# A change to a kernel

A Trainium2 kernel in raw Bass. Each change is traced through the code before it is run; then its result is given, and at the end why.

## The inputs

From the reference program:

~~~python
kernel_name = 'mk_adaln_ffn_d4_seqx_r8_621cd3'
~~~

The reference program's inputs, by name, type and shape:

~~~text
x: float32 [4, 256, 256]
fside_BxSxS_0: float32 [4, 256, 256]
cond_512: float32 [4, 64]
L0_cond_w: float32 [256]
L0_cond_u: float32 [256]
L0_ffn_gate_weight: float32 [128, 256]
L0_ffn_gate_up_proj: float32 [48, 192, 256]
L0_ffn_down_proj: float32 [48, 256, 96]
L0_ffn_old_to_new: int32 [128]
L1_cond_w: float32 [256]
L1_cond_u: float32 [256]
L1_ffn_router_w: float32 [8, 256]
L1_ffn_wg: float32 [8, 256, 176]
L1_ffn_wu: float32 [8, 256, 176]
L1_ffn_wd: float32 [8, 176, 256]
L1_ffn_sg: float32 [256, 352]
L1_ffn_su: float32 [256, 352]
L1_ffn_sd: float32 [352, 256]
L2_cond_w: float32 [256]
L2_cond_u: float32 [256]
L2_ffn_gate_w: float32 [14, 256]
L2_ffn_cls_w: float32 [14, 256]
L2_ffn_extra_scale: float32 [14]
L2_ffn_extra_bias: float32 [14]
L2_ffn_wg: float32 [14, 176, 256]
L2_ffn_wu: float32 [14, 176, 256]
L2_ffn_wd: float32 [14, 256, 176]
L2_ffn_sg: float32 [352, 256]
L2_ffn_su: float32 [352, 256]
L2_ffn_sd: float32 [256, 352]
L3_cond_w: float32 [256]
L3_cond_u: float32 [256]
L3_ffn_gate_weight: float32 [16, 256]
L3_ffn_fc_up_blocks_scale: float32 [16, 16, 128]
L3_ffn_fc_up_global_scale: float32 [1]
L3_ffn_fc_down_blocks_scale: float32 [16, 8, 256]
L3_ffn_fc_down_global_scale: float32 [1]
L3_ffn_fc_up_qweights: int32 [16, 256, 128]
L3_ffn_fc_down_qweights: int32 [16, 128, 256]
~~~

## The kernel

This version passes the check below. Parts that the changes do not touch are left out, as marked.

~~~python
from contextlib import ExitStack
import concourse.bass as bass
from concourse import mybir
P = 128
NB, NT, C = 4, 256, 256
TOK = NB * NT
KT = C // P
HALF = TOK // 2
TT = TOK // P
TH = TT // 2
NL = 4
TD = 64
UNITS = KT * NB
E0, KEPT, CAP, I0 = 128, 48, 96, 96
E1, I1, SH1 = 8, 176, 352
E2, I2, SH2 = 14, 176, 352
# ... lines 17 to 19 left out
CH = [CH0, -(-(E1 * I1 + SH1) // P), (E2 * I2 + SH2) // P]
EG, AG, BG = 4, 32, 3
assert EG * AG == P and AG * BG == CAP and EG * I0 == BG * P
NGR = KEPT // EG
# ... lines 24 to 27 left out
NE = [0, E1, E2, E3]
# ... lines 29 to 31 left out
KG = [0, 2 * (E1 + 1), 2 * (E2 + 1), 2 * E3]
# ... lines 33 to 35 left out
GW = [E0, E1, 2 * E2, E3]
# ... lines 37 to 41 left out
RC = E2 * I2
RBASE = [0, RC - E1 * I1, 0]
EARLY = RBASE[1] // P
Q0 = [0, UNITS + NGR, UNITS + NGR + 5]
QN = [0, 5, 7]
SHQ = [0]
for _l, _n in ((1, E1 * I1), (2, E2 * I2)):
    SHQ.append(SHQ[-1] + (_n + SH1 - 1) // P - _n // P + 1 + len(SHW))
assert Q0[2] + QN[2] == NL * UNITS and 4 * QN[1] <= BK[1] and 4 * QN[2] <= BK[2]
MAGIC = 12582912.0
assert I1 == I2 and SH1 == SH2 and TT * max(GW[1:]) <= 224
F32, F32R, BF16, I32 = mybir.dt.float32, mybir.dt.float32r, mybir.dt.bfloat16, mybir.dt.int32
U16 = mybir.dt.uint16
ALU = mybir.AluOpType
ACT = mybir.ActivationFunctionType
AX = mybir.AxisListType.X
def wait(eng, sem, value):
    if not isinstance(value, int) or value > 0:
        eng.wait_ge(sem, value)
def unpacked(layer, b):
    e = 2 * (b // 4) + b % 4 + 2 * QN[1] * (layer - 1)
    return e if layer < 3 and b % 4 < 2 and b < 4 * QN[layer] and e < E3 else None
def build(nc, xT, fT, cond, wu, o2n_row, o2n_col, gwT, rconst, gscale, wglu, wq, s_up, s_down, sel3,
          ident, tri, iota, out):
    with ExitStack() as ctx:
        def sb(name, shape, dt=F32):
            return ctx.enter_context(nc.sbuf_tensor(name, shape, dt))
        def sem(name):
            return ctx.enter_context(nc.semaphore(name))
        x = sb("x", [P, KT, TOK])
        cnd = sb("cnd", [P, KT, TOK])
        R = sb("R", [P, NL * UNITS, NT])
        fs = sb("fs", [P, UNITS, NT])
        ek = sb("ek", [P, UNITS, NT])
        ekv = sb("ekv", [P, UNITS, NT])
        fwd = sb("fwd", [P, 2, 2, NT])
        bwd = sb("bwd", [P, 2, 2, NT])
        dif = sb("dif", [P, 2, 2, NT])
        te = sb("te", [P, NB, TD])
        tfs = sb("tfs", [P, NB])
        tf = sb("tf", [P, NB])
        tdec = sb("tdec", [P, NB])
        wus = sb("wus", [P, NL, 2, KT])
        wexp = sb("wexp", [P, NL, KT])
        decay = sb("decay", [P, NL * UNITS])
        oscale = sb("oscale", [P, NL * UNITS])
        gws = sb("gws", [P, KT, sum(GW)])
        v8 = sb("v8", [P, TT, 8])
        r8 = sb("r8", [P, 4, TT])
        iota_s = sb("iota_s", [P, E0])
        iota16 = sb("iota16", [P, P], BF16)
        tri16 = sb("tri16", [P, P], BF16)
# ... lines 94 to 99 stand in the diff
        wsd = sb("wsd", [P, len(SHW), C])
        rcs = sb("rcs", [P, 2, E2])
        gsc = sb("gsc", [P, 2])
        ident_s = sb("ident_s", [P, P])
        minus_s = sb("minus_s", [P, P])
        with ExitStack() as layer0:
            def sb0(name, shape, dt=F32):
                return layer0.enter_context(nc.sbuf_tensor(name, shape, dt))
            wup = sb0("wup", [P, 2, 2 * KT, BG * P])
            wdn = sb0("wdn", [I0, 2, EG, C])
            xg = sb0("xg", [P, XG, C])
            xT_g = sb0("xT_g", [P, 2, KT, EG, CAP])
            a0 = sb0("a0", [I0, 2, 2, CAP])
            hT = sb0("hT", [I0, 2, EG, CAP])
            iota_tok = sb0("iota_tok", [P, TOK])
            L = sb0("L", [P, NCH, NV])
            seen = sb0("seen", [P, NCH])
            tokf = sb0("tokf", [P, NCH])
            idx = sb0("idx", [P, NCH], I32)
            gate0 = sb0("gate0", [P, NCH])
            with ExitStack() as routing:
                def sbr(name, shape, dt=F32):
                    return routing.enter_context(nc.sbuf_tensor(name, shape, dt))
                ctok = sbr("ctok", [P, TT, C])
                tri_s = sbr("tri_s", [P, P])
                o2n_ci = sbr("o2n_ci", [P, 1], I32)
                o2n_c = sbr("o2n_c", [P, 1])
                remap = sbr("remap", [P, KEPT])
                remap16 = sbr("remap16", [P, KEPT], BF16)
                miss = sbr("miss", [P, KEPT])
                gwn = sbr("gwn", [P, C])
                gwp = sbr("gwp", [P, KT, KEPT])
                row = sbr("row", [P, P])
                mask4 = sbr("mask4", [P, EG])
                lg0 = sbr("lg0", [P, TT, KEPT])
                mk0 = sbr("mk0", [P, TT, KEPT])
                ex0 = sbr("ex0", [P, TT, KEPT])
                sel16 = sbr("sel16", [P, TT, KEPT], BF16)
                blk_f = sbr("blk_f", [P, TT, KEPT])
                blk16 = sbr("blk16", [P, TT, KEPT], BF16)
                off16 = sbr("off16", [P, TT, KEPT], BF16)
# ... lines 141 to 155 left out
        with ExitStack() as tables:
# ... lines 157 to 162 left out
            lg = sbt("lg", [P, TT, 3 * E3])
# ... lines 164 to 196 left out
        r_ps = ctx.enter_context(nc.psum_tensor("r_ps", [P, 512], F32))
# ... lines 198 to 204 left out
        logits_ready, lgt, rexp, chosen2, pos2_done = (sem("logits_ready"), sem("lgt"), sem("rexp"),
# ... lines 206 to 220 left out
        y_in, fin_done, wkv_done = [sem("y_in0"), sem("y_in1")], sem("fin_done"), sem("wkv_done")
# ... lines 222 to 226 left out
        dif_ready, scan_ready, num_ready, R_ready = (sem("dif_ready"), sem("scan_ready"),
# ... lines 228 to 250 left out
        def batches(tensor, hf):
            return tensor[:, 0:UNITS, :].rearrange("p (k b) n -> p k (b n)", k=KT
# ... lines 253 to 256 left out
        def unit(tensor, q):
            return tensor[:, bass.ds(q, 1), :].rearrange("p a n -> p (a n)")
        def unit_back(tensor, q):
            return unit(tensor, q)[:, ::-1]
        @block.sync
        def _(sp):
            def load_group(g):
                s = g % 2
                wait(sp, u0_done, 2 * (g - 1))
# ... lines 266 to 269 left out
                wait(sp, d0_done, BG * (g - 1))
# ... lines 271 to 273 left out
            sp.dma_start(batches(fs, 0), fT.rearrange("k p n -> p k n")[:, :, 0:HALF]).then_inc(in_fs[0], 16)
# ... lines 275 to 277 left out
            for dst, src in ((o2n_ci[:, :], o2n_col),
                             (rcs[:, :, :].rearrange("p a n -> p (a n)"),
                              rconst.to_broadcast([P, 2 * E2])),
# ... lines 281 to 283 left out
            sp.dma_start(batches(fs, 1), fT.rearrange("k p n -> p k n")[:, :, HALF:TOK]
# ... lines 285 to 306 left out
            def load_shared(layer):
                first = NE[layer] * I1
                wait(sp, shd_done, NSH * (layer - 1))
# ... lines 310 to 328 left out
            def load_block(layer, b):
                n = B0[layer] + b
                w = n % WB
                wait(sp, bd_done, n - WB + 1)
# ... lines 333 to 343 left out
            def load_q(e):
                s = e % 2
                wait(sp, w3o_ready, e - 1)
# ... lines 347 to 400 left out
        def _(pe):
# ... lines 402 to 424 left out
            def wkv_sums(o):
                q, buf = UNIT0[o], o % 2
                bank = y_ps[:, buf, 1, :]
# ... lines 428 to 430 left out
                wait(pe, R_ready, 3 * (o - 1))
                pe.wait_ge(eukv_ready, o + 1)
                add(num, ident_s, dif[:, buf, 0, :], True, False)
                add(den, ident_s, unit(R, q), False, False)
                pe.wait_ge(scan_ready, o + 1)
                add(num, minus_s, unit(ekv, q), False, False)
                add(den, minus_s, unit(ek, q), False, False)
                add(bank, ident_s, fwd[:, buf, :, :].rearrange("p f n -> p (f n)"), False, False)
                add(bank, ident_s, bwd[:, buf, :, :].rearrange("p f n -> p (f n)"), False, True
# ... lines 440 to 450 left out
            def turn_c(layer, hf):
                wait(pe, ctok_ready, 4 * layer + 2 * hf)
# ... lines 453 to 480 left out
            def turn_x(g, b):
                j = g * BG + b
                pe.wait_ge(xg_in[j % XG], 16 * (j // XG + 1))
                wait(pe, xT_ready, j)
# ... lines 485 to 488 left out
            def up0(g, pair):
# ... lines 490 to 493 left out
                wait(pe, hT_ready, 2 * g + pair)
# ... lines 495 to 503 left out
            def down0(g):
# ... lines 505 to 507 left out
                for b in range(BG):
                    if b == 0:
                        wait(pe, o_lo_ready, BG * g - 1)
                    if b == 2:
                        wait(pe, o_lo_ready, BG * g)
# ... lines 513 to 553 left out
            def shared_gate(layer, k):
# ... lines 555 to 561 left out
                wait(pe, sha_ready, gk_)
# ... lines 563 to 566 left out
            def shared_up(layer, k):
                j, hf = k // 2, k % 2
                gk_, m, tok = NSH * (layer - 1) + k, SHW[k // 2], slice(hf * HALF, (hf + 1) * HALF)
                wait(pe, shh_ready, gk_)
# ... lines 571 to 584 left out
            def block_turn(layer, b):
                n = B0[layer] + b
                pe.wait_ge(xs_in[n % XB], 16 * (n // XB + 1))
                wait(pe, xs_ready, n)
                wait(pe, bht_ready, min(n - 2, B0[layer] + BK[layer]) if b >= 2 else B0[layer])
# ... lines 590 to 593 left out
            def block_up(layer, b, e):
# ... lines 595 to 597 left out
                wait(pe, bh_ready, n - 1)
# ... lines 599 to 615 left out
            def turn_h(layer, b):
# ... lines 617 to 619 left out
                wait(pe, bht_ready, n)
# ... lines 621 to 627 left out
            def block_down(layer, b, e):
# ... lines 629 to 631 left out
                wait(pe, o_ready, n)
# ... lines 633 to 721 left out
                    if b + 2 < BK[layer]:
                        block_turn(layer, b + 2)
                    if b + 1 < BK[layer]:
                        block_up(layer, b + 1, after)
                    turn_h(layer, b)
                    if b:
                        block_down(layer, b - 1, before)
                block_down(layer, BK[layer] - 1, this)
                if shared:
                    for k in range(SHEAD, NSH):
                        shared_gate(layer, k)
                        shared_up(layer, k)
                        if k > SHEAD:
                            shared_down(layer, k - 1)
                    shared_down(layer, NSH - 1)
                for hf in range(2):
                    final(layer, hf)
        @block.scalar
        def _(act):
            def sigmoid_x(layer, hf):
                for m in range(KT):
                    if layer:
                        act.wait_ge(x_ready, 4 * (layer - 1) + 2 * hf + m + 1)
                    elif hf == m == 0:
                        act.wait_ge(in_x, 16)
                    act.activation(blk(cnd, hf, m), blk(x, hf, m), ACT.Sigmoid).then_inc(sig_ready, 1)
            def route_exp(hf):
                act.wait_ge(shifted, hf + 1)
                act.activation(ex0[:, of_half(hf), :], lg0[:, of_half(hf), :], ACT.Exp).then_inc(exp0_ready, 1)
            def route_rows(hf):
                act.wait_ge(chosen0, hf + 1)
                act.activation(V[:, hf, 0, :, :], sel16[:, of_half(hf), :], ACT.Copy, scale=row1[:, 0:1])
                for i in range(TH):
                    ins = act.activation(V[:, hf, 1, i, :], sel16[:, hf * TH + i, :], ACT.Copy,
                                         scale=float(P * (hf * TH + i)))
                ins.then_inc(V_ready, 1)
            def store_c(layer, hf):
                for n in range(TH // 2):
                    act.wait_ge(ctok_turned, 4 * layer + 2 * hf + n + 1)
                    i = hf * TH + 2 * n
# ... lines 762 to 771 stand in the diff
                act.activation(ex[:, :, 0:n], lg[:, :, 0:n], ACT.Exp).then_inc(rexp, 1)
            def shared_silu(layer, k):
                n, m = NSH * (layer - 1) + k, SHW[k // 2]
                act.wait_ge(shg_done, n + 1)
                wait(act, shh_ready, n - 1)
                act.activation(act_sh[0:m, k % 2, :], u_ps[0:m, :], ACT.Silu).then_inc(sha_ready, 1)
            def bank2(n):
                return u_ps if n % 2 == 0 else g_ps[:, 0, :]
            def block_move(layer, b):
                n = B0[layer] + b
                act.wait_ge(xs_turned, n + 1)
                wait(act, bu_done, n - 1)
                act.activation(xT_s[:, n % 2, :, :].rearrange("p k n -> p (k n)"), r_ps[:, 0:KT * P], ACT.Copy
                               ).then_inc(xs_ready, 1)
            def block_act(layer, b):
                n = B0[layer] + b
                act.wait_ge(bu_done, n + 1)
                wait(act, bh_ready, n - 1)
                m, f = (I1, ACT.Silu) if layer < 3 else (I3, ACT.Relu)
                act.activation(a_s[:, n % 2, 0:m], bank2(n)[:, 0:m], f).then_inc(ba_ready, 1)
            def move_h(layer, b):
                n = B0[layer] + b
                act.wait_ge(bt_done, n + 1)
                wait(act, bd_done, n - 1)
                m, k = (IH, 2) if layer < 3 else (P, 1)
                act.activation(hT_s[0:m, n % 2, 0:k, :].rearrange("p h n -> p (h n)"),
                               r_ps[0:m, KT * P:(KT + k) * P], ACT.Copy).then_inc(bht_ready, 1)
            def block_out(layer, b):
                n = B0[layer] + b
                act.wait_ge(bd_done, n + 1)
                wait(act, y_out[n % OB], 16 * (n // OB))
                act.activation(o_s[:, n % OB, :], g_ps[:, 1, n % 2 * C:(n % 2 + 1) * C], ACT.Copy
                               ).then_inc(o_ready, 1)
            def gate_diagonals(layer, i):
                if i == 0:
                    act.wait_ge(gk_ready, layer)
                for j in range(2):
                    ins = act.activation(diag[:, j, i, :], ident_s[:, :], ACT.Copy, scale=gk[:, j, i:i + 1])
                if i == TT - 1:
                    ins.then_inc(diag_ready, 1)
            def scale_w3(e):
                act.wait_ge(deq_ready, e + 1)
                wait(act, w3_in[e % 2], 16 * (e // 2))
# ... lines 815 to 819 left out
            def exp_uk(layer):
                act.wait_ge(uk_more, layer)
                e = R[:, layer * UNITS:(layer + 1) * UNITS, :]
                act.activation(e, e, ACT.Exp).then_inc(euk_ready, 1)
            def move_x(g, b):
                j = g * BG + b
                act.wait_ge(xg_turned, j + 1)
                if b == 0:
                    wait(act, u0_done, 2 * (g - 1))
# ... lines 829 to 831 left out
            def silu0(g, pair):
                act.wait_ge(u0_done, 2 * g + pair + 1)
                wait(act, hT_ready, 2 * g + pair - 1)
                bank = u_ps[0:I0, 0:4 * CAP].rearrange("p (e q n) -> p e q n", e=2, q=2)
                act.activation(a0[:, pair, :, :], bank[:, :, 0, :], ACT.Silu).then_inc(a0_ready, 1)
            def out_hi(g, b):
                j = g * BG + b
                act.wait_ge(d0_done, j + 2 if b == 0 else j + 1)
                wait(act, comb_done, j - BG + 1)
                act.activation(o_hi[:, b, :], g_ps[:, b // 2, b % 2 * C:(b % 2 + 1) * C], ACT.Copy,
                               scale=gate0[:, j:j + 1]).then_inc(o_hi_ready, 1)
            act.wait_ge(in_wu, 16)
            act.activation(wexp[:, :, :], wus[:, :, 0, :], ACT.Exp).then_inc(act_done, 1)
            act.wait_ge(act_done, 1)
            act.activation(wexp[:, :, :], wexp[:, :, :], ACT.Exp, scale=-1.0).then_inc(wexp_ready, 1)
            act.wait_ge(tf_ready, 1)
            act.activation(tf[:, :], tfs[:, :], ACT.Exp, scale=-1.0).then_inc(tf_ready, 1)
            for hf in range(2):
                act.wait_ge(kmin_ready, hf + 1)
                act.activation(batches(ek, hf), batches(ek, hf), ACT.Exp).then_inc(ek_ready, 1)
                act.wait_ge(uk_ready, hf + 1)
                act.activation(batches(R, hf), batches(R, hf), ACT.Exp).then_inc(euk_ready, 1)
            for hf in range(2):
                sigmoid_x(0, hf)
            act.wait_ge(gwt_done, 1)
            act.activation(gwn[:, :], r_ps[:, 0:C], ACT.Copy).then_inc(gwn_ready, 1)
            act.wait_ge(gwp_done, 1)
            act.activation(gwp[:, :, :].rearrange("p k e -> p (k e)"), u_ps[:, 0:KT * KEPT], ACT.Copy
                           ).then_inc(gwp_ready, 1)
            for hf in range(2):
                store_c(0, hf)
                route_exp(hf)
                route_rows(hf)
            for layer in range(1, NL):
                exp_uk(layer)
            for b in range(BG):
                move_x(0, b)
            act.wait_ge(gate0_ready, 1)
            for g in range(NGR):
                for b in range(BG):
                    if g + 1 < NGR:
                        move_x(g + 1, b)
                    if b < 2:
                        silu0(g, b)
                for b in range(BG):
                    out_hi(g, b)
            for layer in range(1, NL):
                shared = layer < 3
# ... lines 880 to 889 stand in the diff
                if shared:
                    for k in range(SHEAD):
                        shared_silu(layer, k)
                block_move(layer, 0)
                block_move(layer, 1)
                block_act(layer, 0)
                for b in range(BK[layer]):
                    if b + 2 < BK[layer]:
                        block_move(layer, b + 2)
                    if b + 1 < BK[layer]:
                        block_act(layer, b + 1)
                    move_h(layer, b)
                    if b:
                        block_out(layer, b - 1)
                    if b < TT:
                        gate_diagonals(layer, b)
                    e = unpacked(layer, b)
                    if e is not None:
                        scale_w3(e)
                block_out(layer, BK[layer] - 1)
                if shared:
                    for k in range(SHEAD, NSH):
                        shared_silu(layer, k)
        @block.vector
        def _(dve):
            count = [0]
            def link(ins):
                count[0] += 1
                ins.then_inc(dve_done, 1)
                dve.wait_ge(dve_done, count[0])
            def scans(q, src_q, buf):
                dec = decay[:, bass.ds(q, 1)].to_broadcast([P, NT])
                for n, src in enumerate((ekv, ek)):
                    dve.tensor_tensor_scan(fwd[:, buf, n, :], dec, unit(src, src_q), 0.0, ALU.mult, ALU.add)
                    last = dve.tensor_tensor_scan(bwd[:, buf, n, ::-1], dec, unit_back(src, src_q), 0.0,
                                                  ALU.mult, ALU.add)
                last.then_inc(scan_ready, 1)
            def invert(o, buf, sums=None):
                dve.wait_ge(num_ready, o + 1)
                den = fwd[:, buf, 1, :]
# ... lines 930 to 933 left out
            def ratio(o, q, buf, sums=None):
                dve.wait_ge(R_ready, o * 3 + 2)
                dve.scalar_tensor_tensor(out=unit(R, q), in0=fwd[:, buf, 0, :] if sums is None else sums[:, 0:NT],
                                         scalar=oscale[:, bass.ds(q, 1)], in1=fwd[:, buf, 1, :],
# ... lines 938 to 942 left out
            dve.tensor_scalar(batches(ek, 0), batches(fs, 0), 30.0, None, ALU.min).then_inc(kmin_ready, 1)
            dve.wait_ge(in_wu, 16)
            def add_u0(hf):
                for kt in range(KT):
                    units = half_units(hf, kt)
                    ins = dve.tensor_scalar(R[:, units, :], fs[:, units, :], wus[:, 0, 1, kt:kt + 1], 30.0,
                                            ALU.add, ALU.min)
                ins.then_inc(uk_ready, 1)
            def weigh(hf):
                dve.wait_ge(ek_ready, hf + 1)
                link(dve.tensor_tensor(batches(ekv, hf), batches(ek, hf), batches(fs, hf), ALU.mult))
            add_u0(0)
            dve.wait_ge(tf_ready, 2)
            link(dve.tensor_scalar(tf[:, :], tf[:, :], 1.0, None, ALU.add))
            link(dve.reciprocal(tf[:, :], tf[:, :]))
            link(dve.tensor_scalar(tdec[:, :], tf[:, :], 0.5, 0.5, ALU.mult, ALU.add))
# ... lines 959 to 964 left out
            link(dve.tensor_scalar(oscale[:, :].rearrange("p (a b) -> p a b", b=NB),
                                   tf[:, :].unsqueeze(1).to_broadcast(shape), 0.2, 0.8,
# ... lines 967 to 974 left out
            def router0_tables():
# ... lines 976 to 984 left out
                dve.tensor_reduce(row1[:, :], row[:, :], AX, ALU.add)
                link(dve.tensor_scalar(remap[:, :], iota_s[:, 0:KEPT], o2n_c[:, 0:1], None, ALU.is_equal))
                dve.tensor_copy(remap16[:, :], remap[:, :]).then_inc(tables_ready, 1)
                link(dve.tensor_scalar(row1[:, :], row1[:, :], 1.0, None, ALU.add))
                dve.tensor_scalar(spare[:, :], iota_s[:, 0:BK[3]], float(P), float(2 * TOK), ALU.mult, ALU.add)
                for j in range(2):
                    cols = slice(j * TT, (j + 1) * TT)
                    dve.tensor_scalar(code[:, 0, cols], row1[:, 0:1].to_broadcast([P, TT]), 2.0, j - 1.0,
# ... lines 993 to 995 left out
                link(dve.tensor_scalar(spare[:, :], spare[:, :], row1[:, 0:1], None, ALU.add))
# ... lines 997 to 1001 left out
            for o in range(UNITS // 2 - 1):
# ... lines 1003 to 1005 left out
                if o == 0:
                    dve.wait_ge(in_fs[1], 16)
                    dve.tensor_scalar(batches(ek, 1), batches(fs, 1), 30.0, None, ALU.min
# ... lines 1009 to 1011 left out
            finish0(UNITS // 2 - 1)
            def cond(layer, hf):
                for m in range(KT):
                    dve.wait_ge(sig_ready, 4 * layer + 2 * hf + m + 1)
                    q = layer * UNITS + m * NB + hf * NB // 2
                    dve.tensor_tensor(blk(cnd, hf, m), blk(cnd, hf, m),
                                      R[:, q:q + NB // 2, :].rearrange("p a n -> p (a n)"), ALU.mult
# ... lines 1019 to 1029 left out
            def softmax_parts(layer, src, n):
                link(dve.tensor_reduce(r8[:, 0, :], src, AX, ALU.max))
                dve.tensor_tensor(lg[:, :, 0:n], src, spread(r8[:, 0, :], n), ALU.subtract
                                  ).then_inc(lgt, 1)
                dve.wait_ge(rexp, [0, 1, 3, 4][layer])
# ... lines 1035 to 1037 left out
            def choose(src, n):
                order = iota_s[:, 0:n].unsqueeze(1).to_broadcast([P, TT, n])
                for j in range(2):
# ... lines 1041 to 1047 left out
                    if j == 0:
                        left = lg[:, :, 0:n]
# ... lines 1050 to 1075 left out
            def slots(layer):
# ... lines 1077 to 1082 left out
                link(dve.tensor_tensor(nb[:, 1, 0:n], incl[:, 0:n], nb[:, 0, 0:n], ALU.subtract))
                at = lg[:, :, 0:n]
# ... lines 1085 to 1106 left out
                link(dve.tensor_tensor(less[:, 0:k, 0:n], incl[:, 0:n].unsqueeze(1).to_broadcast([P, k, n]),
                                       iota_s[:, 0:k].unsqueeze(2).to_broadcast([P, k, n]), ALU.is_le))
                link(dve.tensor_reduce(bef[:, 0:k], less[:, 0:k, 0:n], AX, ALU.add))
                dve.tensor_scalar(be[:, 0:k], bef[:, 0:k], float(n - 1), None, ALU.min).then_inc(be_ready, 1)
            def read_lists2(layer):
                k = BK[layer]
                o = 224 + (TT + 1) * E3
                dve.wait_ge(lists2_done, layer)
                link(dve.tensor_reduce(took[:, 0:k], r_ps[:, o:o + 2 * k].rearrange("p (v k) -> p k v", v=2), AX, ALU.add))
                link(dve.tensor_scalar(half_t[:, 0:k], took[:, 0:k], 0.5, -0.75, ALU.mult, ALU.add))
                link(dve.tensor_scalar(half_t[:, 0:k], half_t[:, 0:k], MAGIC, None, ALU.add))
                dve.tensor_scalar(idx_g[:, 0:k], half_t[:, 0:k], -MAGIC, 0.0, ALU.add, ALU.max).then_inc(idxg_ready, 1)
                link(dve.tensor_scalar(empty[:, 0:k], took[:, 0:k], 0.5, None, ALU.is_lt))
                link(dve.tensor_tensor(empty[:, 0:k], empty[:, 0:k], spare[:, 0:k], ALU.mult))
                link(dve.tensor_tensor(took[:, 0:k], took[:, 0:k], empty[:, 0:k], ALU.add))
                dve.tensor_scalar(idx_s[:, 0:k], took[:, 0:k], -1.0, None, ALU.add).then_inc(idx2_ready, 1)
            def shared_product(layer, k):
                n, m = NSH * (layer - 1) + k, SHW[k // 2]
                dve.wait_ge(sha_ready, n + 1)
                dve.wait_ge(shu_done, n + 1)
                wait(dve, shd_done, n - 1)
                dve.tensor_tensor(h_sh[0:m, k % 2, :], act_sh[0:m, k % 2, :], g_ps[0:m, 0, :], ALU.mult
                                  ).then_inc(shh_ready, 1)
            def block_hidden(layer, b):
                n = B0[layer] + b
                wait(dve, bt_done, n - 1)
                bank = u_ps if n % 2 == 0 else g_ps[:, 0, :]
                dve.wait_ge(ba_ready, n + 1)
                if layer < 3:
                    dve.tensor_tensor(h_s[:, n % 2, :], a_s[:, n % 2, :], bank[:, I1:2 * I1], ALU.mult
                                      ).then_inc(bh_ready, 1)
                else:
                    a = a_s[:, n % 2, 0:P]
                    dve.tensor_tensor(h_s[:, n % 2, 0:P], a, a, ALU.mult).then_inc(bh_ready, 1)
            def unpack(e):
                s = e % 2
                dve.wait_ge(q_in[s], 16 * (2 + KT) * (e // 2 + 1))
                dve.scalar_tensor_tensor(out=raw_s[:, s, :], in0=raw_q[:, s, :], scalar=-8.0, in1=raw_s[:, s, :],
                                         op0=ALU.add, op1=ALU.mult).then_inc(deq_ready, 1)
            def wkv_part(q, ph):
                buf, dec = q % 2, decay[:, q:q + 1].to_broadcast([P, NT])
                num, den = fwd[:, buf, 0, :], fwd[:, buf, 1, :]
                both = fwd[:, buf, :, :].rearrange("p f n -> p (f n)")
                if ph < 2:
                    src = (ekv, ek)[ph]
                    dve.tensor_tensor_scan(fwd[:, buf, ph, :], dec, unit(src, q % UNITS), 0.0, ALU.mult, ALU.add)
                    link(dve.tensor_tensor_scan(bwd[:, buf, ph, ::-1], dec, unit_back(src, q % UNITS), 0.0,
                                                ALU.mult, ALU.add))
                elif ph == 2:
                    link(dve.tensor_tensor(both, both, bwd[:, buf, :, :].rearrange("p f n -> p (f n)"), ALU.add))
                    dve.wait_ge(dif_ready, (q - UNITS) * 2 + 2)
                    link(dve.tensor_tensor(both, both, dif[:, buf, :, :].rearrange("p f n -> p (f n)"), ALU.add))
                    link(dve.tensor_scalar(den, den, 1e-8, None, ALU.max))
                else:
                    link(dve.reciprocal(den, den))
                    dve.scalar_tensor_tensor(out=unit(R, q), in0=num, scalar=oscale[:, q:q + 1], in1=den,
                                             op0=ALU.mult, op1=ALU.mult).then_inc(wkv_done, 1)
                    dve.wait_ge(wkv_done, q - Q0[1] + 1)
            def magnitude(dst, src):
                return dve.scalar_tensor_tensor(out=dst, in0=src, scalar=-1.0, in1=src, op0=ALU.mult,
                                                op1=ALU.max)
            def route_choose(hf):
                half = of_half(hf)
                dve.wait_ge(logits0_done, hf + 1)
                link(dve.tensor_tensor(lg0[:, half, :], y_ps[:, 0, hf, 0:TH * KEPT].rearrange("p (i e) -> p i e", e=KEPT),
                                       miss[:, :].unsqueeze(1).to_broadcast([P, TH, KEPT]), ALU.add))
                for i in range(TT)[half]:
                    ins = dve.max(v8[:, i, :], lg0[:, i, :])
                link(ins)
                for i in range(TT)[half]:
                    ins = dve.match_replace(mk0[:, i, :], v8[:, i, :], lg0[:, i, :], MARK)
                link(ins)
                dve.tensor_scalar(sel16[:, half, :], mk0[:, half, :], MARK, None, ALU.is_equal).then_inc(chosen0, 1)
                dve.tensor_tensor(lg0[:, half, :], lg0[:, half, :],
                                  v8[:, half, 0:1].to_broadcast([P, TH, KEPT]), ALU.subtract).then_inc(shifted, 1)
            def route_gates(hf):
                half = of_half(hf)
                dve.wait_ge(exp0_ready, hf + 1)
                e, left = ex0[:, half, :], lg0[:, half, :]
                link(dve.scalar_tensor_tensor(out=e, in0=mk0[:, half, :], scalar=MARK, in1=e,
                                              op0=ALU.is_equal, op1=ALU.mult))
                link(dve.tensor_reduce(r8[:, 2, half], e, AX, ALU.add))
                link(dve.reciprocal(r8[:, 3, half], r8[:, 2, half]))
                link(dve.tensor_tensor(e, e, r8[:, 3, half].unsqueeze(2).to_broadcast([P, TH, KEPT]), ALU.mult))
                link(dve.tensor_copy(V[:, hf, 2, :, :], e))
                link(dve.tensor_tensor(left, e, V[:, hf, 2, :, :], ALU.subtract))
                link(dve.tensor_copy(V[:, hf, 3, :, :], left))
                link(dve.tensor_tensor(V[:, hf, 4, :, :], left, V[:, hf, 3, :, :], ALU.subtract))
            def route_slots(hf):
                half = of_half(hf)
                dve.wait_ge(pos_done, hf + 1)
                p = y_ps[:, 1, hf, 0:TH * KEPT].rearrange("p (i e) -> p i e", e=KEPT)
                b = blk_f[:, half, :]
                link(dve.tensor_scalar(b, p, AG - 0.5, None, ALU.is_gt))
                link(dve.scalar_tensor_tensor(out=b, in0=p, scalar=2 * AG - 0.5, in1=b, op0=ALU.is_gt, op1=ALU.add))
# ... lines 1202 to 1205 left out
                wait(dve, lists_done, hf)
# ... lines 1207 to 1217 left out
                ins.then_inc(AB_ready, 1)
            def read_lists():
                n = NCH * NV // 2
                dve.wait_ge(lists_done, 2)
                mask = mask4[:, :].unsqueeze(1).to_broadcast([P, n, EG])
                for k, bank in enumerate((u_ps, r_ps)):
                    ins = dve.tensor_tensor(M[:, k * n:(k + 1) * n, :],
                                            bank[:, 0:n * EG].rearrange("p (k e) -> p k e", e=EG), mask, ALU.mult)
                link(ins)
                link(dve.tensor_reduce(L[:, :, :].rearrange("p j v -> p (j v)"), M[:, :, :], AX, ALU.add))
                link(dve.tensor_tensor(seen[:, :], L[:, :, 0], L[:, :, 1], ALU.add))
                dve.tensor_scalar(tokf[:, :], seen[:, :], -1.0, None, ALU.add)
                dve.tensor_scalar(idx[:, :], seen[:, :], -1.0, 0.0, ALU.add, ALU.max).then_inc(idx_ready, 1)
                link(dve.tensor_tensor(gate0[:, :], L[:, :, 3], L[:, :, 4], ALU.add))
                dve.tensor_tensor(gate0[:, :], gate0[:, :], L[:, :, 2], ALU.add).then_inc(gate0_ready, 1)
                dve.wait_ge(gate0_ready, 1)
            def place_tokens(g, b):
                j = g * BG + b
                wait(dve, comb_done, j - BG + 1)
                dve.tensor_scalar(P1[:, b, :], iota_tok[:, :], tokf[:, j:j + 1], None, ALU.is_equal
                                  ).then_inc(P1_ready, 1)
            def hidden0(g, pair):
                dve.wait_ge(a0_ready, 2 * g + pair + 1)
                wait(dve, d0_done, BG * (g - 1))
                bank = u_ps[0:I0, 0:4 * CAP].rearrange("p (e q n) -> p e q n", e=2, q=2)
                dve.tensor_tensor(hT[:, g % 2, 2 * pair:2 * pair + 2, :], a0[:, pair, :, :], bank[:, :, 1, :],
                                  ALU.mult).then_inc(hT_ready, 1)
            def out_lo(g, b):
                j = g * BG + b
                dve.wait_ge(o_hi_ready, j + 2 if b == 0 else j + 1)
                dve.scalar_tensor_tensor(out=o_lo[:, b, :], in0=g_ps[:, b // 2, b % 2 * C:(b % 2 + 1) * C],
                                         scalar=gate0[:, j:j + 1], in1=o_hi[:, b, :].bitcast(F32),
                                         op0=ALU.mult, op1=ALU.subtract).then_inc(o_lo_ready, 1)
            def router(layer):
                n = NE[layer]
                rp = r_ps[:, 0:TT * GW[layer]].rearrange("p (i e) -> p i e", i=TT)
                dve.wait_ge(logits_ready, layer)
                if layer == 1:
                    softmax_parts(1, rp, n)
                    choose(ex[:, :, 0:n], n)
# ... lines 1258 to 1263 stand in the diff
                    link(dve.reciprocal(r8[:, 3, :], r8[:, 1, :]))
                    link(dve.tensor_tensor(ex[:, :, 0:n], ex[:, :, 0:n], spread(r8[:, 3, :], n), ALU.mult))
                    link(dve.tensor_tensor(lg[:, :, E2:2 * E2], ex[:, :, 0:n],
                                           rcs[:, 1:2, :].to_broadcast([P, TT, n]), ALU.add))
                    choose(lg[:, :, E2:2 * E2], n)
                    link(dve.tensor_tensor(ex[:, :, 0:n], ex[:, :, 0:n],
                                           rcs[:, 0:1, :].to_broadcast([P, TT, n]), ALU.mult))
                    link(dve.tensor_scalar(ex[:, :, 0:n], ex[:, :, 0:n], 1.0, None, ALU.add))
                    gates_of(ex[:, :, 0:n], n, False)
                else:
                    a, b, z = (lg[:, :, j * n:(j + 1) * n] for j in range(3))
                    dve.tensor_scalar(a, rp, 0.0, None, ALU.min)
                    link(dve.tensor_copy(z, rp))
                    dve.scalar_tensor_tensor(out=b, in0=z, scalar=-1.0, in1=z, op0=ALU.mult, op1=ALU.min)
                    link(dve.tensor_reduce(r8[:, 0, :], a, AX, ALU.max))
                    dve.tensor_tensor(a, a, spread(r8[:, 0, :], n), ALU.subtract).then_inc(lgt, 1)
                    dve.wait_ge(rexp, 4)
                    link(dve.tensor_scalar(ex[:, :, n:2 * n], ex[:, :, n:2 * n], 1.0, None, ALU.add))
                    link(dve.reciprocal(ex[:, :, n:2 * n], ex[:, :, n:2 * n]))
                    link(dve.tensor_tensor(ex[:, :, 0:n], ex[:, :, 0:n], ex[:, :, n:2 * n], ALU.mult))
                    dve.tensor_reduce(r8[:, 1, :], ex[:, :, 0:n], AX, ALU.add)
                    choose(ex[:, :, 0:n], n)
                    gates_of(ex[:, :, 0:n], n, True)
            weigh(1)
            cond(0, 0)
            missing()
            scans0(4)
            route_choose(0)
            finish0(4)
            scans0(5)
            route_gates(0)
            finish0(5)
            scans0(6)
            route_slots(0)
            finish0(6)
            scans0(7)
            finish0(7)
            cond(0, 1)
            route_choose(1)
            route_gates(1)
# ... lines 1304 to 1306 left out
            for g in range(NGR):
                q = UNITS + g
                hidden0(g, 0)
                scans(q, q % UNITS, q % 2)
# ... lines 1311 to 1319 left out
            q = UNITS + NGR - 1
# ... lines 1321 to 1325 left out
            for layer in range(1, NL):
# ... lines 1327 to 1338 left out
                for b in range(BK[layer]):
                    block_hidden(layer, b)
                    if layer < 3 and b < 4 * QN[layer]:
                        wkv_part(Q0[layer] + b // 4, b % 4)
# ... lines 1343 to 1353 left out
        def _(pool):
            def wkv_dif(o, q, src_q, buf):
                e, dv, d = unit(R, q), dif[:, buf, 0, :], dif[:, buf, 1, :]
                pool.tensor_tensor(d, e, unit(ek, src_q), ALU.subtract).then_inc(dif_ready, 1)
                pool.wait_ge(dif_ready, (o - UNITS) * 2 + 1)
                pool.tensor_tensor(dv, d, unit(fs, src_q), ALU.mult).then_inc(dif_ready, 1)
            def wkv_sum(o, buf):
                pool.wait_ge(scan_ready, o + 1)
                pool.wait_ge(dif_ready, (o - UNITS) * 2 + 2)
                s = fwd[:, buf, :, :].rearrange("p f n -> p (f n)")
                pool.tensor_tensor(s, s, bwd[:, buf, :, :].rearrange("p f n -> p (f n)"), ALU.add
                                   ).then_inc(sum_ready, 1)
                pool.wait_ge(sum_ready, o - UNITS + 1)
                pool.tensor_tensor(s, s, dif[:, buf, :, :].rearrange("p f n -> p (f n)"), ALU.add
                                   ).then_inc(num_ready, 1)
            def euk_v(o):
                if o == UNITS // 2:
                    pool.wait_ge(euk_ready, 2)
                wait(pool, num_ready, o - 1)
                pool.tensor_tensor(dif[:, o % 2, 0, :], unit(R, UNIT0[o]), unit(fs, UNIT0[o]), ALU.mult
# ... lines 1374 to 1379 left out
            def add_u(layer):
                for kt in range(KT):
                    q = layer * UNITS + kt * NB
                    ins = pool.tensor_scalar(R[:, q:q + NB, :], fs[:, kt * NB:(kt + 1) * NB, :],
                                             wus[:, layer, 1, kt:kt + 1], 30.0, ALU.add, ALU.min)
                ins.then_inc(uk_more, 1)
            def gather(g, b):
                j = g * BG + b
                wait(pool, xg_turned, j - XG + 1)
# ... lines 1389 to 1392 left out
            for o in range(UNITS):
                euk_v(o)
                if o == 1:
                    tables()
                if o == 3:
                    pool.wait_ge(in_fs[1], 16)
                if o in (3, 5, 7):
                    add_u(o // 2)
            pool.wait_ge(idx_ready, 1)
            pool.wait_ge(ctab_in, 32)
            for g in range(2):
                for b in range(BG):
                    gather(g, b)
            for g in range(NGR):
                q = UNITS + g
                if q % UNITS == 0:
                    pool.wait_ge(euk_ready, 2 + q // UNITS)
                pool.wait_ge(num_ready, q - 1)
                wkv_dif(q, q, q % UNITS, q % 2)
                for b in range(BG):
                    if g + 2 < NGR:
                        gather(g + 2, b)
                    if b == 1:
                        wkv_sum(q, q % 2)
            def gather2(layer, b):
                n = B0[layer] + b
                wait(pool, xs_turned, n - XB + 1)
                pool.indirect_dma_start(out=xs[:, n % XB, :], out_offset=None, in_=ctab,
                                        in_offset=bass.IndirectOffsetOnAxis(ap=idx_g[:, b:b + 1], axis=0)
                                        ).then_inc(xs_in[n % XB], 16)
            def scatter2(layer, b):
                n = B0[layer] + b
                pool.wait_ge(o_ready, n + 1)
                pool.indirect_dma_start(out=ybuf, out_offset=bass.IndirectOffsetOnAxis(ap=idx_s[:, b:b + 1], axis=0),
                                        in_=o_s[:, n % OB, :], in_offset=None).then_inc(y_out[n % OB], 16)
            pool.wait_ge(euk_ready, 1 + NL)
            pool.wait_ge(num_ready, Q0[1])
            for layer in range(1, NL):
                pool.wait_ge(idxg_ready, layer)
                pool.wait_ge(ctab_in, 32 * (layer + 1))
                for b in range(XB):
                    gather2(layer, b)
                for b in range(BK[layer]):
                    if b and b + XB - 1 < BK[layer]:
                        gather2(layer, b + XB - 1)
                    if layer < 3 and b < 4 * QN[layer] and b % 4 == 0:
                        q = Q0[layer] + b // 4
                        wait(pool, wkv_done, q - Q0[1] - 1)
                        wkv_dif(q, q, q % UNITS, q % 2)
                    if b == 0:
                        pool.wait_ge(idx2_ready, layer)
                    else:
                        scatter2(layer, b - 1)
                scatter2(layer, BK[layer] - 1)
def constants():
    import numpy as np
    sels = []
    for n_exp, inter, shared, chunks in ((KEPT, I0, 0, CH[0]), (E1, I1, SH1, CH[1]), (E2, I2, SH2, CH[2])):
        rows = n_exp + (shared > 0)
        s = np.zeros((P, chunks * P), np.float32)
        for e in range(n_exp + (shared > 0)):
            cols = slice(e * inter, (e + 1) * inter) if e < n_exp else slice(e * inter, e * inter + shared)
            s[e, cols] = 1.0
            s[rows + e, cols] = 1.0
        sels.append(s.reshape(P, chunks, P).transpose(1, 0, 2))
    sel3 = np.zeros((E3, KG[3], P), np.float32)
    for e in range(E3):
        sel3[e, [e, E3 + e], :] = 1.0
    tri = np.triu(np.ones((P, P), np.float32), 1)
    iota = np.tile(np.arange(E0, dtype=np.float32), (P, 1))
    return sels, sel3, np.eye(P, dtype=np.float32), tri, iota
def pack_glu(gate, up, down, sel, chunks):
    import numpy as np
    pad = chunks * P - gate.shape[1]
    gate, up = (np.pad(a, ((0, 0), (0, pad))) for a in (gate, up))
    down = np.pad(down, ((0, pad), (0, 0)))
    gu = [a.reshape(KT, P, chunks, P).transpose(2, 1, 0, 3).reshape(chunks, P, KT * P) for a in (gate, up)]
    return np.concatenate(gu + [sel, down.reshape(chunks, P, C)], axis=2)
def kernel(**inputs):
    import numpy as np
    import concourse.bacc as bacc
    from concourse import mybir as _mybir
    from concourse.bass_utils import run_bass_kernel_spmd
    a = {k: np.asarray(v) for k, v in inputs.items()}
    sels, sel3, ident, tri, iota = constants()
    def rows(w):
        return w.reshape(-1, C).T
    def cols(w):
        return w.transpose(0, 2, 1).reshape(-1, C)
    gu = a["L0_ffn_gate_up_proj"]
    packs = [pack_glu(rows(gu[:, :I0]), rows(gu[:, I0:]), cols(a["L0_ffn_down_proj"]), sels[0], CH[0])]
    flat = {n: a["L1_ffn_" + n].transpose(1, 0, 2).reshape(C, -1) for n in ("wg", "wu")}
    packs.append(pack_glu(np.concatenate([flat["wg"], a["L1_ffn_sg"]], 1),
# ... lines 1486 to 1519 left out
~~~

## The check

Each version is built for the chip and then run in the instruction-level simulator with its race detector on. The run must end, and the outputs must be finite and agree with the reference within bounds. A version can fail by a data race, a semaphore race, a deadlock, NaN or inf, wrong values, a read of memory that it has not written, or a refusal by the build. The simulator fills memory that was never written with NaN and refuses most reads of bytes that still belong to an earlier tile.

## Change 1, to the kernel above

~~~diff
--- before.py
+++ after.py
@@ -94,6 +94,7 @@
         ones16 = sb("ones16", [P, P], BF16)
         ones_f = sb("ones_f", [P, E3])
         row1 = sb("row1", [P, 1])
+        scrap = sb("scrap", [P, 1])
         spare = sb("spare", [P, BK[3]])
         code = sb("code", [P, 2, 2 * TT], BF16)
         wsu = sb("wsu", [P, 2 * KT, SH1])
@@ -762,10 +763,12 @@
                     dst = (ctok2 if layer else ctok)[:, i:i + 2, :]
                     act.activation(dst, g_ps[:, n, :].rearrange("p (i c) -> p i c", c=C), ACT.Copy
                                    ).then_inc(ctok_ready, 1)
-            def scores_silu(layer):
+            def scores_sigmoid(layer):
                 act.wait_ge(logits_ready, layer)
                 scores = r_ps[:, 0:TT * 2 * E2].rearrange("p (i e) -> p i e", i=TT)
-                act.activation(lg[:, :, E2:2 * E2], scores[:, :, E2:2 * E2], ACT.Silu).then_inc(rexp, 1)
+                act.activation(lg[:, :, E2:2 * E2], scores[:, :, E2:2 * E2], ACT.Sigmoid).then_inc(rexp, 1)
+            def table_of(function):
+                act.activation(scrap[:, :], row1[:, :], function)
             def router_exp(layer):
                 n = 2 * E3 if layer == 3 else NE[layer]
                 act.wait_ge(lgt, layer)
@@ -880,10 +883,12 @@
                 sigmoid_x(layer, 0)
                 sigmoid_x(layer, 1)
                 if layer == 2:
-                    scores_silu(layer)
+                    scores_sigmoid(layer)
+                    table_of(ACT.Exp)
                     store_c(layer, 0)
                     router_exp(layer)
                 else:
+                    table_of(ACT.Exp)
                     router_exp(layer)
                     store_c(layer, 0)
                 store_c(layer, 1)
@@ -1258,6 +1263,7 @@
                     gates_of(ex[:, :, 0:n], n, True)
                 elif layer == 2:
                     dve.wait_ge(rexp, 2)
+                    link(dve.tensor_tensor(lg[:, :, E2:2 * E2], rp[:, :, n:2 * n], lg[:, :, E2:2 * E2], ALU.mult))
                     link(dve.tensor_tensor(lg[:, :, 0:n], rp[:, :, 0:n], lg[:, :, E2:2 * E2], ALU.mult))
                     link(magnitude(lg[:, :, 0:n], lg[:, :, 0:n]))
                     softmax_parts(2, lg[:, :, 0:n], n)
~~~

### Trace

1. Hunks in order.
   - Hunk 1 adds the SBUF tensor `scrap` [P,1], fp32.
   - Hunk 2 renames `scores_silu` to `scores_sigmoid`, with function Sigmoid, the same `lg[:, :, E2:2 * E2]` output and the same `rexp` increment. It also adds `table_of`, which reads `row1`, writes `scrap` and has no semaphore.
   - Hunk 3 calls `table_of(ACT.Exp)` once in each of layers 1, 2 and 3.
   - Hunk 4 adds one linked DVE multiply, `r_ps` columns n:2n times `lg[:, :, E2:2E2]`, in place.

2. `rexp` count. Layer 1 `router_exp` makes 1, layer 2 `scores_sigmoid` makes 2, layer 2 `router_exp` makes 3 and layer 3 makes 4. The waits are `dve.wait_ge(rexp, 2)` and `[0, 1, 3, 4][layer]`. `table_of` carries no increment, so the counts hold. ACT's layer 2 exp waits for `lgt`, which DVE raises in `softmax_parts(2, ...)` after its wait for 2. No cycle arises.

3. Arithmetic of the multiply. The sigmoid of the score is written first, then multiplied by the raw score: s * sigmoid(s), which is silu(s). `rp` in layer 2 has `GW[2] = 2 * E2 = 28` columns per tile and n = 14, so `rp[:, :, 14:28]` is [128, 8, 14]. `lg[:, :, 14:28]` has the same shape, and ACT read `scores[:, :, E2:2 * E2]`, the same columns. The value meets the old one up to rounding.

4. Legality and order of the multiply. One input is PSUM and one SBUF, with an SBUF output; the Trainium skill's PSUM page allows VectorE at most one PSUM tensor input. The output coincides with in1 element for element. Does the next DVE line see the product? `link` increments `dve_done` and waits for it, so yes. Does ACT still read bank `r_ps` then? The wait for `rexp` 2 follows the completion of the sigmoid. ACT next runs `table_of`, SBUF only, and `store_c(2, 0)`, which reads `g_ps`. The next printed DVE line reads `rp[:, :, 0:n]` from the same bank, so the bank is already held through that point.

5. Who writes `row1` before ACT reads it? `dve.tensor_reduce(row1, row)`, then `link(tensor_scalar(row1, row1, 1.0, None, ALU.add))`. ACT already read `row1` as a scale in `route_rows`, after `chosen0`, which DVE raises after those tables. `table_of` comes later on ACT, so the read is of written, ordered bytes. No later writer is printed.

6. `scrap` is written three times by ACT and read by nobody. ScalarE's queue is strict FIFO, and hundreds of ACT instructions with cross-engine waits stand between one layer's write and the next. A write-after-write report is a small risk; no other engine touches it. Its 4 bytes of payload are small growth, and the total cannot be formed from the printed lines.

7. What value does Exp receive? `row1` scales the selection in `V[:, hf, 0]`, while `V[:, hf, 1]` carries `P * tile`. `read_lists` adds them into `seen` and subtracts 1 to get the token number. So `row1` must be p + 1 in partition p, from 1 to 128. `spare` and `code` use it the same way.
   - Partition 0: exp(1) = 2.718.
   - Partition 63: exp(64) is about 6.2e27, finite.
   - Partition 87: exp(88) is about 1.65e38, finite.
   - Partition 88: exp(89) is about 4.5e38, above the fp32 maximum of 3.40e38.
   - Partition 127: exp(128) is about 3.9e55, also above.
   The call has no scale, so the default argument is the raw value. Partitions 88 to 127 of `scrap` become inf at the first `table_of`, in layer 1.

8. Does the inf reach an output? Nothing reads `scrap`, so the output stays finite. The remaining question is whether the check looks at instruction results. The stated check says outputs must be finite, while the failure class also counts inf "on the way". Other exponentials in the kernel are bounded: `ALU.min` with 30.0 before `exp_uk` and `ek`, and the maximum subtracted before the softmax exponents. The new one is unbounded.

9. Table effect. The ScalarE page says loads are placed by the compiler before each activation that needs one, so a dummy Exp only moves a load. Sigmoid follows `sigmoid_x`, so no function is missing.

10. Weighing. Counts, shapes, PSUM order and silu arithmetic close. The only certain oddity is inf in 40 partitions of `scrap` in layer 1, on every schedule. It does no harm to values, but a finiteness test on each instruction's result would stop there. The forecast is inf on the way, with a sizeable chance of a pass if only outputs are tested.

Verdict before the run: it produces NaN or inf (chance of passing: 40 in 100).

### Result

The version produced NaN or inf.

~~~text
NonfiniteError: dt.float32@row1_set:[[1, 128], [1, 1]]_acted has 40 nonfinite elements, 31.25%
~~~

## Trying a fix

Step 7 found this fault. The message's `row1` is the operand of `table_of`, and its 40 nonfinite elements, 31.25% of 128, are partitions 88 to 127. The Exp needs a bounded argument; scaling inside `table_of` cures all three calls and leaves `row1` intact.

~~~diff
--- before.py
+++ after.py
@@ -769,5 +769,5 @@
                 act.activation(lg[:, :, E2:2 * E2], scores[:, :, E2:2 * E2], ACT.Sigmoid).then_inc(rexp, 1)
             def table_of(function):
-                act.activation(scrap[:, :], row1[:, :], function)
+                act.activation(scrap[:, :], row1[:, :], function, scale=0.0)
             def router_exp(layer):
                 n = 2 * E3 if layer == 3 else NE[layer]
~~~

With scale 0.0 the argument is zero in each partition, so `scrap` receives 1.0 in all three layers. An immediate scale of 0.0 already occurs in `route_rows` for its first tile. No count or space changes. What the early stop may have hidden is a report on the unsignalled rewrites of `scrap`, or a fault in the added multiply; ACT's cross-engine waits between the rewrites and the wait for `rexp` 2 speak against both. Chance of passing: 88 in 100.

The patched version passed the check.

The run confirms that the result of the scaled Exp stays finite and that neither the added multiply nor the repeated `scrap` writes draw a report; the patched version was not run on a chip. The patch cures the overflow and gives up nothing, since all three Exp calls remain. The partition numbers 88 to 127 rest on the left-out filling of `row`; the message gives a count alone. No other printed call passes `row1` through Exp.

## Why change 1 failed

An activation result that is not finite fails the version even when no printed line reads it. The rule comes from the message together with the check's NaN-or-inf clause. Before the change, ScalarE took `row1` as the scale of a Copy in `route_rows`, where such values stay small; no printed Exp took it as input. Since `scrap` is not read, the inf would not reach an output on a chip.

The trace in hindsight. The forecast was right, and step 7 decided it. Step 8 holds a false statement: "Other exponentials in the kernel are bounded", naming only the 30.0 clamp and the subtracted maximum. `act.activation(wexp[:, :, :], wus[:, :, 0, :], ACT.Exp)` has neither. Step 2's list of waits is incomplete: layer 3 does not call `softmax_parts` in its printed branch but waits with its own `dve.wait_ge(rexp, 4)`, and the count still holds. Step 8 also quotes "on the way", words that the printed check does not contain; it says "NaN or inf".

Steps 5 and 7 rested partly on left-out lines: the filling of `row` and the call of `router0_tables` are not printed. The count of 40 supports the p + 1 reading. Step 8's open doubt, whether a result that nobody reads is tested, is settled for an activation: it is.

To carry over. When an activation is added, even a dummy one that only brings a table in early, compute the function over the actual range of its argument, since this checker rejects an activation's inf even in a scratch buffer that nothing reads.
